# A change to a kernel

A Trainium2 kernel in raw Bass. Each change is traced through the code before it is run; then its result is given, and at the end why.

## The inputs

From the reference program:

~~~python
kernel_name = 'mk_seq_postln_d1_jaxref_r4_f0de2a'
~~~

The reference program's inputs, by name, type and shape:

~~~text
L0_attn_x: float32 [4, 1024, 256]
L0_attn_time_decay: float32 [256]
L0_attn_time_mix_k: float32 [256]
L0_attn_time_mix_v: float32 [256]
L0_attn_time_mix_r: float32 [256]
L0_attn_time_mix_g: float32 [256]
L0_attn_W_r: float32 [256, 256]
L0_attn_W_k: float32 [256, 256]
L0_attn_W_v: float32 [256, 256]
L0_attn_W_g: float32 [256, 256]
L0_attn_W_o: float32 [256, 256]
L0_attn_ln_gamma: float32 [256]
L0_attn_ln_beta: float32 [256]
L0_ffn_w_gate: float32 [704, 256]
L0_ffn_w_up: float32 [704, 256]
L0_ffn_w_down: float32 [256, 704]
~~~

## The kernel

This version passes the check below. Parts that the changes do not touch are left out, as marked.

~~~python
from contextlib import ExitStack
import concourse.bass as bass
from concourse import mybir
F32 = mybir.dt.float32
F32R = mybir.dt.float32r
I32 = mybir.dt.int32
ALU = mybir.AluOpType
ACT = mybir.ActivationFunctionType
AX = mybir.AxisListType
P = 128
B, T, C = 4, 1024, 256
HEADS, D = 16, 16
HID = 704
BLK = 16
KC = C // P
TPB = T // P
MID = P // 2 - 1
NH = (HID + P - 1) // P
HPAD = NH * P
HH = HID // 2
# ... lines 21 to 25 left out
BELOW = 1.0 - 2.0 ** -23
R, V, G, K = range(4)
# ... lines 28 to 34 stand in the diff
        self.b, self.c, self.back = b, c, back
# ... lines 36 to 41 stand in the diff
    if isinstance(value, int) and value <= 0:
        return
    eng.wait_ge(sem, value)
def tile_at(b, c):
    def tile(lag):
        if isinstance(b, int):
            g = b * TPB + c - lag
            return Tile(g // TPB, g % TPB) if 0 <= g < B * TPB else None
        return Tile(b, (c - lag) % TPB, (c - lag) // TPB)
    return tile
def run_tiles(eng, step, looped, ahead=0, early=None):
    def whole(tile, c=None):
        step(tile)
        if early and c is not None:
            early(c)
    for c in range(TPB):
        whole(tile_at(0, c), c)
    last = B - 1 if ahead else B
    if looped:
        with eng.Fori(1, last) as b:
            for c in range(TPB):
                whole(tile_at(b, c))
    else:
        for g in range(TPB, last * TPB):
# ... lines 66 to 71 stand in the diff
        run(False)
    with eng.If(too_fast == 1):
        run(True)
def build(nc, x, time_decay, mix_k, mix_v, mix_r, mix_g, w_r, w_k, w_v, w_g, w_o, gamma, beta,
          w_gate, w_up, w_down, out):
    with ExitStack() as ctx:
        def sb(name, shape, dt=F32):
            return ctx.enter_context(nc.sbuf_tensor(name, shape, dt))[:]
        def sem(name):
            return ctx.enter_context(nc.semaphore(name))
        bank = [ctx.enter_context(nc.psum_tensor(f"bank{i}", [P, 512], F32))[:] for i in range(8)]
        B_T, B_PA, B_PB, B_S0, B_S1, B_O, B_GATE, B_UP = bank
        w_bank = (B_GATE, B_UP)
        ident = sb("ident", [P, P])
# ... lines 86 to 102 left out
        ipow_t = sb("ipow_t", [P, KC, P])
        ipow = sb("ipow", [P, C])
# ... lines 105 to 109 left out
        late = sb("late", [P, 4 * HID + HH])
        gu_in = late[:, 0:2 * NH * C].rearrange("p (i j c) -> p i j c", i=2, j=NH)
        hid, h_grid, h_mag = (late[:, i * HID:(i + 1) * HID] for i in range(3))
        sig_h = late[:, 3 * HID:4 * HID].rearrange("p (a n) -> p a n", a=2)
        late_down = sb("late_down", [P, KC * HID])
        down_in = late_down.rearrange("p (m n) -> p m n", m=KC)
        y_out = late_down[:, 2 * C:4 * C].rearrange("p (a n) -> p a n", a=2)
# ... lines 117 to 122 stand in the diff
        x_tok = sb("x_tok", [P, XR, C])
        xb = sb("xb", [P, 2, C])
        x_t = sb("x_t", [P, 2, KC, P + 1])
# ... lines 126 to 138 left out
        s_half = sb("s_half", [P, KC, 2 * D])
        state = sb("state", [P, 2, KC, 2 * D])
# ... lines 141 to 147 stand in the diff
        scan_carry = scores[:, 0, 5, 0:KC * D]
        select_row = scores[:, 0, 6, 0:D]
# ... lines 150 to 154 left out
        x_grid = sb("x_grid", [P, C])
        x_mag = sb("x_mag", [P, C])
        x_scale = sb("x_scale", [P, C // BLK])
# ... lines 158 to 164 stand in the diff
        hq_t = sb("hq_t", [P, 2, NH, P])
        q_grid = hq
        q_mag = hq_t.rearrange("p a j n -> p a (j n)")
        small_in, w_loaded, gate_loaded, ffn_loaded = (
            sem("small_in"), sem("w_loaded"), sem("gate_loaded"), sem("ffn_loaded"))
# ... lines 170 to 172 left out
        w_tr, w_moved = sem("w_tr"), sem("w_moved")
        q_step = [sem(f"q_step{i}") for i in range(2)]
        q_ready = sem("q_ready")
        tabs_moved = sem("tabs_moved")
        zeroed = sem("zeroed")
# ... lines 178 to 182 left out
        x_tr, r_v_done, g_k_done, v_tr, s_done = (sem("x_tr"), sem("r_v_done"), sem("g_k_done"),
                                                 sem("v_tr"), sem("s_done"))
        o_done, u_done, wo_done, xq_tr, gu_done = (sem("o_done"), sem("u_done"), sem("wo_done"),
                                                  sem("xq_tr"), sem("gu_done"))
        h_tr, down_done = sem("h_tr"), sem("down_done")
        x_moved, x_t_ready, rv_ready, sg_ready, v_tok_ready = (
            sem("x_moved"), sem("x_t_ready"), sem("rv_ready"), sem("sg_ready"), sem("v_tok_ready"))
        r_par_ready = sem("r_par_ready")
        tanh_ready, x1_ready, x_norm_ready = sem("tanh_ready"), sem("x1_ready"), sem("x_norm_ready")
        x_rstd, y_rstd = sem("x_rstd"), sem("y_rstd")
        x_mean, y_mean = sem("x_mean"), sem("y_mean")
        s_moved, sig_ready, xq_t_ready, h_t_ready = (sem("s_moved"), sem("sig_ready"),
                                                    sem("xq_t_ready"), sem("h_t_ready"))
# ... lines 196 to 199 left out
        shifted, mixed, kd_ready, attn_ready, s_added, s_half_ready = (
            sem("shifted"), sem("mixed"), sem("kd_ready"), sem("attn_ready"), sem("s_added"),
            sem("s_half_ready"))
# ... lines 203 to 209 stand in the diff
        out_rows = out.rearrange("b (c p) f -> (b c) p f", p=P)
        def heads(ap):
# ... lines 212 to 217 left out
        def blocks(ap, n):
            return ap.rearrange("p (a k) -> p a k", a=n)
        def per_block(ap, n):
            return ap[:, 0:n].unsqueeze(2).broadcast_to([ap.shape[0], n, BLK])
        pieces = []
# ... lines 223 to 229 left out
        def _(sp):
# ... lines 231 to 238 left out
            for c in range(2):
                sp.dma_start(x_tok[:, c, :], x_rows[c]).then_inc(x_in[c], 16)
            for i, w in enumerate([w_r, w_v, w_g, w_k, w_o]):
                sp.dma_start(w_in[:, i], w.rearrange("(m p) c -> p m c", p=P)).then_inc(w_loaded, 16)
            full = (NH - 1) * P
            for i, w in enumerate([w_gate, w_up]):
                sp.dma_start(gu_in[:, i, 0:NH - 1], w[0:full, :].rearrange("(m p) c -> p m c", p=P)
                             ).then_inc((gate_loaded, ffn_loaded)[i], 16)
                sp.dma_start(gu_in[0:HID - full, i, NH - 1], w[full:HID, :]
                             ).then_inc((gate_loaded, ffn_loaded)[i], 16)
            sp.dma_start(down_in, w_down.rearrange("(m p) c -> p m c", p=P)).then_inc(ffn_loaded, 16)
            def step(tile):
                t = tile(-2)
# ... lines 252 to 258 stand in the diff
                                 ).then_inc(y_stored[t.c % 2], 16)
            run_tiles(sp, step, False, ahead=2)
            for i in range(2):
                sp.wait_ge(y_stored[i], 16 * B * TPB // 2 + 1)
        @blk.gpsimd
        def _(pool):
# ... lines 265 to 301 left out
            def mask(t, q):
                wait(pool, s_moved, t.count(QUADS, q + 1))
                a = scores[:, t.c % 2, 4 * q:4 * q + 4, :]
                g.affine_select(out=a, in_=a, compare_op=ALU.is_ge, fill=0.0, base=0,
# ... lines 306 to 324 stand in the diff
                if t is not None:
# ... lines 326 to 331 left out
                    rstd_of(t, 1, general)
# ... lines 333 to 339 stand in the diff
                    nb = HID // BLK
                    g.tensor_tensor(blocks(hq[:, t.c % 2, 0:HID], nb), blocks(h_grid, nb),
                                    per_block(h_scale, nb), ALU.mult).then_inc(hq_ready, 1)
                t = tile(1)
                if t is not None:
                    wait(pool, sg_ready, t.count(1, 1))
# ... lines 346 to 351 left out
                    mask(t, 3)
# ... lines 353 to 361 stand in the diff
                rows, cols = w.shape
                a = q_grid[0:rows, n % 2, 0:cols]
                pool.wait_ge(q_step[n % 2], QN * (n // 2 + 1))
# ... lines 365 to 377 stand in the diff
            def run(general):
# ... lines 379 to 385 stand in the diff
        def _(act):
# ... lines 387 to 389 left out
            act.wait_ge(edecay_done, 1)
# ... lines 391 to 398 stand in the diff
                s.copy(half_decay[rows], B_S0[rows, 0:C].rearrange("p (k n) -> p k n", k=KC)[:, :, rows]
                       ).then_inc(tabs_moved, 1)
            act.wait_ge(zeroed, 2)
            for i in range(5):
                act.wait_ge(w_tr, i + 1)
# ... lines 404 to 425 stand in the diff
                wait(act, o_done, t.count(1, -1))
                src = (B_S0, B_S1)[q % 2].rearrange("p (h n) -> p h n", h=4)
                s.copy(scores[:, t.c % 2, 4 * q:4 * q + 4, :], src).then_inc(s_moved, 1)
            def gate(t, i):
                wait(act, gu_done, t.count(2, i + 1))
                wait(act, hid_step, t.count(2, i - 1))
                s.activation(sig_h[:, i], B_GATE[:, 0:HH], ACT.Silu).then_inc(sig_ready, 1)
            def normalised(dst, src, i, sem):
                s.activation(dst, src, ACT.Identity, bias=nmr[:, i:i + 1], scale=rstd[:, i:i + 1]
# ... lines 435 to 450 stand in the diff
                    s.copy(xq_hi[:, t.c % 2], B_T[:, 0:C].rearrange("p (k n) -> p k n", k=KC)
                           ).then_inc(xq_copied, 1)
                t = tile(1)
                if t is not None:
                    wait(act, r_v_done, t.count(1, 1))
                    wait(act, o_used, t.count(1, -3))
                    s.copy(rv[:, t.c % 4].rearrange("p a k n -> p (a k n)"), B_PA).then_inc(rv_ready, 1)
                    if not general:
                        wait(act, s_done, t.count(QUADS, -QUADS))
                        for par in range(2):
                            s.activation(r_par[:, t.c % 2, :, par],
                                         B_PA[:, 0:C].rearrange("p (k n) -> p k n", k=KC),
                                         ACT.Copy, scale=parity[:, par:par + 1]
                                         ).then_inc(r_par_ready, 1)
# ... lines 465 to 469 left out
                    s.activation(sig_g[:, t.c % 2], sig_g[:, t.c % 2], ACT.Copy, bias=0.5, scale=0.5
                                 ).then_inc(sg_ready, 1)
                t = None if general else tile(2)
# ... lines 473 to 493 stand in the diff
                    wait(act, u_used, t.count(1, -3))
                    s.copy(v_tok[:, t.c % 4], B_T[:, 0:C]).then_inc(v_tok_ready, 1)
                t = None if general else tile(2)
# ... lines 497 to 506 stand in the diff
                    s.copy(hq_t[:, t.c % 2, 0:4], B_PA.rearrange("p (h n) -> p h n", h=4)
                           ).then_inc(h_t_ready, 1)
                    s.copy(hq_t[:, t.c % 2, 4:6], B_PB[:, 0:256].rearrange("p (h n) -> p h n", h=2)
# ... lines 510 to 526 stand in the diff
                mm = t_.matmul(B_S0[:, k * P:(k + 1) * P], block, diag[:, k],
                               start=True, stop=True)
            mm.then_inc(block_mm, 1)
            pe.wait_ge(w_loaded, 16 * 5)
            def room(n):
                wait(pe, w_moved, n - 1)
            for n in range(5):
                room(n)
                for k in range(KC):
                    for m in range(KC):
                        mm = t_.transpose(w_bank[n % 2][:, k * C + m * P:k * C + (m + 1) * P],
                                          w_in[:, n, m, k * P:(k + 1) * P], ident)
                mm.then_inc(w_tr, 1)
            def turn_gate_up(m):
                pe.wait_ge(q_ready, 3 * (m + 1))
                n = 5 + 4 * m
                for k in range(KC):
                    for lo, hi in ((0, 4), (4, NH)):
                        room(n)
                        for j in range(lo, hi):
                            rows = min(P, HID - j * P)
                            mm = t_.transpose(w_bank[n % 2][:, (j - lo) * P:(j - lo) * P + rows],
                                              gu_in[0:rows, m, j, k * P:(k + 1) * P],
                                              ident[0:rows, 0:rows])
                        mm.then_inc(w_tr, 1)
                        n += 1
            def turn_down():
                pe.wait_ge(q_ready, len(pieces))
                for j in range(NH):
                    n = 13 + j
                    room(n)
                    rows = min(P, HID - j * P)
                    for m in range(KC):
# ... lines 560 to 572 stand in the diff
                if half == 0:
                    wait(pe, rv_ready, t.count(1, 1))
                    wait(pe, r_par_ready, t.count(2, 2))
                wait(pe, s_moved, t.count(QUADS, 2 * half))
                for hf in range(KC):
                    for i in range(2):
                        q = 2 * half + i
                        rows = slice(32 * q, 32 * q + 32)
                        mm = t_.matmul((B_S0, B_S1)[i][:, hf * 256:hf * 256 + 256],
# ... lines 582 to 586 left out
            def sums_of(t):
# ... lines 588 to 599 left out
                if t.c:
                    wait(pe, state_ready, t.affine(TPB - 1, t.c))
                    for hf in range(KC):
                        for p in range(4):
                            rows = slice(32 * p, 32 * p + 32)
# ... lines 605 to 607 left out
            def outs_of(t):
                wait(pe, s_masked, t.count(QUADS, QUADS))
                for i in range(4):
                    hf, par = i // 2, i % 2
                    for q in range(QUADS):
                        row = 32 * q
                        h = 8 * hf + 2 * q + par
                        mm = t_.matmul(B_O[row:row + 32, hf * P:(hf + 1) * P],
                                       kd[:, t.c % 4, 32 * h:32 * h + 32], scores[:, t.c % 2, 4 * q + i],
# ... lines 617 to 626 stand in the diff
                    parts = [(x, w, k) for x, w in ((xq_hi, gu_hi), (xq_hi, gu_lo), (xq_lo, gu_hi))
                             for k in range(KC)]
                    for n, (x, w, k) in enumerate(parts):
                        mm = t_.matmul(b[:, 0:HH], x[:, t.c % 2, k], w[:, k, o + i * HH:o + (i + 1) * HH],
# ... lines 631 to 639 stand in the diff
                wait(pe, sg_ready, t.count(1, 0))
                wait(pe, kd_ready, t.count(1, 0))
                for i in (R, V):
                    for m in range(KC):
                        for k in range(KC):
                            o = (i * KC + m) * P
                            mm = t_.matmul(B_PA[:, o:o + P], proj_t[:, i, k, m * P:(m + 1) * P],
                                           mix[:, t.c % 2, i, k], start=(k == 0), stop=(k == KC - 1))
                mm.then_inc(r_v_done, 1)
            def project_g_k(t, general):
# ... lines 650 to 653 left out
                if general:
                    for m in range(KC):
                        for k in range(KC):
                            mm = t_.matmul(B_PB[:, C + m * P:C + (m + 1) * P],
                                           proj_t[:, K, k, m * P:(m + 1) * P],
                                           mix[:, t.c % 2, K, k], start=(k == 0), stop=(k == KC - 1))
                else:
                    for k in range(KC):
                        mm = t_.matmul(B_PB[:, C:2 * C], mix[:, t.c % 2, K, k], proj_t[:, K, k],
                                       start=(k == 0), stop=(k == KC - 1))
                mm.then_inc(g_k_done, 1)
            def spread_heads(t):
                for hf in range(KC):
                    with pe.Fori(0, D) as j:
                        wait(pe, rv_ready, t.count(1, 1))
                        pe.wait_ge(scan_step, t.count(SCAN * KC * D, SCAN * D * hf) + SCAN * j + 2)
                        for b, i in ((B_S0, 1), (B_S1, 0)):
# ... lines 671 to 707 stand in the diff
                    project_r_v(t, general)
# ... lines 709 to 714 left out
                    scores_of(t, 0)
# ... lines 716 to 729 stand in the diff
                    mm.then_inc(v_tr, 1)
# ... lines 731 to 754 stand in the diff
                            wait(pe, h_t_ready, t.count(2, 1 + j // 4))
                        mm = t_.matmul(B_PA[:, 0:C], hq_t[:, t.c % 2, j], down_t[:, j],
                                       start=(j == 0), stop=(j == NH - 1))
# ... lines 758 to 764 stand in the diff
            def settle_dve():
# ... lines 766 to 769 left out
            def grid(k, src, dst, nb, scale, inv, mag, sem, at):
                rows = src.shape[0]
                s3, d3, m = blocks(src, nb), blocks(dst, nb), mag[0:rows, 0:nb * BLK]
                sc, iv = scale[0:rows, 0:nb], inv[0:rows, 0:nb]
                if k:
                    wait(dve, sem, at(k))
                if k == 0:
                    ins = v.tensor_reduce(sc, s3, AX.X, ALU.max, apply_absolute_value=True)
                elif k == 1:
                    ins = v.tensor_scalar(sc, sc, 1.0 / 6.0, 1e-12, ALU.mult, ALU.max)
                elif k == 2:
                    ins = v.reciprocal(iv, sc)
                elif k == 3:
                    ins = v.scalar_tensor_tensor(d3, s3, -BELOW, per_block(inv[0:rows], nb),
                                                 ALU.mult, ALU.mult)
                elif k == 4:
                    ins = v.tensor_scalar(m.bitcast(I32), dst.bitcast(I32), TWO_UP, ROUND_UP,
                                          ALU.bitwise_and, ALU.bitwise_or)
                elif k == 5:
                    ins = v.scalar_tensor_tensor(dst, m, ROUND, dst, ALU.max, ALU.add)
                else:
                    ins = v.scalar_tensor_tensor(dst, m, ROUND, dst, ALU.max, ALU.subtract)
                ins.then_inc(sem, 1)
# ... lines 793 to 800 left out
            first = block.rearrange("p (a b i) -> p b a i", b=2, i=D)[:, :, :, 0]
# ... lines 802 to 812 left out
            for k in range(KC):
                v.tensor_tensor_scan(pow_t[:, k], tab_decay[:, k:k + 1].broadcast_to([P, P]),
                                     zeros, inv_up[:, k:k + 1], ALU.mult, ALU.add
                                     ).then_inc(tab_step, 1)
            dve.wait_ge(tab_step, 7)
            v.reciprocal(ipow_t, pow_t).then_inc(tab_step, 1)
# ... lines 819 to 855 stand in the diff
                if k == 0:
# ... lines 857 to 860 left out
                else:
                    v.tensor_scalar(veps[:, n:n + 1], mv[:, n, 1:2], EPS, None, ALU.add
                                    ).then_inc(sem, 1)
            def scan_heads(t):
# ... lines 865 to 867 left out
                for hf in range(KC):
# ... lines 869 to 871 left out
                    with dve.Fori(0, D) as j:
# ... lines 873 to 884 left out
                        v.tensor_tensor_scan(scan_state, decay[:, hf:hf + 1].broadcast_to([P, P]),
                                             scan_kv, carry, ALU.mult, ALU.add
# ... lines 887 to 891 left out
                        dve.wait_ge(scan_step, done + SCAN * j + 6)
# ... lines 893 to 899 stand in the diff
                    if i == 0:
                        wait(dve, shifted, t0.count(1, 1))
                        wait(dve, r_v_done, t0.count(1, -1))
                        wait(dve, g_k_done, t0.count(1, -1))
                    for k in range(KC):
                        ins = v.scalar_tensor_tensor(
                            mix[:, t0.c % 2, i, k], shift[:, t0.c % 2, k], mu[:, i, k:k + 1],
# ... lines 907 to 912 stand in the diff
                        wait(dve, hid_step, t6.count(2, 2))
                        wait(dve, hq_ready, t6.count(1, 0))
                    grid(k, hid, h_grid, HID // BLK, h_scale, h_inv, h_mag, hquant_step,
                         lambda i: t6.count(QN, i))
                def xgrid(k):
                    if t4 is None:
                        return
# ... lines 920 to 926 stand in the diff
                        if k == 0:
                            wait(dve, wo_done, t4.count(1, 1))
                        norm(k, B_GATE[:, 0:C], 0, ln_step, t4, 1)
                def norm2(k):
                    if t4 is not None:
                        if k == 0:
                            wait(dve, ln_step, t4.count(LN, 5))
                        norm(k, u, 1, ln_step, t4, 6)
                def norm3(k):
                    if t7 is not None:
                        if k == 0:
                            wait(dve, ln2_step, t7.count(LN2, 1))
# ... lines 939 to 962 left out
                if moves:
                    part = B_O[:, 256:256 + 4 * D].rearrange("p (k n) -> p k n", k=KC)
                    wait(dve, state_ready, t4.affine(TPB - 1, t4.c))
                    if t4.c == 0:
                        v.tensor_copy(s_part, part).then_inc(s_added, 1)
# ... lines 968 to 971 left out
                if moves:
                    wait(dve, s_added, t4.affine(TPB - 1, t4.c + 1))
                    v.tensor_tensor(s_half, s_part, half_decay, ALU.mult).then_inc(s_half_ready, 1)
                if moves:
                    nt = t4.c + 1
                    wait(dve, s_half_ready, t4.affine(TPB - 1, t4.c + 1))
                    v.tensor_tensor(state[:, nt % 2], s_half, half_decay, ALU.mult
                                    ).then_inc(state_ready, 1)
# ... lines 980 to 986 stand in the diff
                norm3(1)
                norm1(0)
                if t5 is not None:
                    wait(dve, xq_copied, t5.count(1, 1))
                    wait(dve, gu_done, t5.count(2, -2))
                    v.tensor_tensor(xq_lo[:, t5.c % 2],
                                    B_T[:, 0:C].rearrange("p (k n) -> p k n", k=KC),
                                    xq_hi[:, t5.c % 2].bitcast(F32), ALU.subtract
                                    ).then_inc(xq_t_ready, 1)
# ... lines 996 to 1016 left out
                if t1 is not None:
# ... lines 1018 to 1020 left out
                    if general:
                        v.tensor_copy(kd[:, t1.c % 4, 0:C], B_PB[:, C:2 * C]).then_inc(kd_ready, 1)
                    else:
                        v.tensor_tensor(heads(kd[:, t1.c % 4]),
                                        B_PB[:, C:2 * C].rearrange("p (a b i) -> p a b i", b=2, i=D),
                                        ipow.rearrange("p (a b i) -> p a b i", b=2, i=D), ALU.mult
                                        ).then_inc(kd_ready, 1)
# ... lines 1028 to 1031 left out
                for k in range(QN):
                    xgrid(k)
# ... lines 1034 to 1040 stand in the diff
                    v.tensor_reduce(select_row, ident.rearrange("p (h j) -> p j h", j=D), AX.X,
# ... lines 1042 to 1050 stand in the diff
        "L0_attn_time_mix_r", "L0_attn_time_mix_g", "L0_attn_W_r", "L0_attn_W_k", "L0_attn_W_v",
        "L0_attn_W_g", "L0_attn_W_o", "L0_attn_ln_gamma", "L0_attn_ln_beta", "L0_ffn_w_gate",
# ... lines 1053 to 1065 left out
    for i, (shape, dtype) in enumerate(_OUTS):
# ... lines 1067 to 1072 left out
~~~

## The check

Each version is built for the chip and then run in the instruction-level simulator with its race detector on. The run must end, and the outputs must be finite and agree with the reference within bounds. A version can fail by a data race, a semaphore race, a deadlock, NaN or inf, wrong values, a read of memory that it has not written, or a refusal by the build. The simulator fills memory that was never written with NaN and refuses most reads of bytes that still belong to an earlier tile.

## Change 1, to the kernel above

~~~diff
--- before.py
+++ after.py
@@ -28,7 +28,8 @@
 XR = 8
 SAFE_DECAY = 1.0
 SCAN = 6
-LAG_MAX = 7
+FFN = 3
+LAG_MAX = 7 + FFN
 TAB, LN, LN2, QN = 10, 8, 4, 7
 class Tile:
     def __init__(self, b, c, back=0):
@@ -36,6 +37,8 @@
     def count(self, per_tile, more):
         value = self.affine(per_tile * TPB, per_tile * self.c + more)
         return min(value, per_tile * B * TPB) if isinstance(value, int) else value
+    def first(self):
+        return isinstance(self.b, int) and self.b == 0 and self.c == 0
     def affine(self, per_batch, more):
         return self.b * per_batch + (more + per_batch * self.back)
 def wait(eng, sem, value):
@@ -66,6 +69,8 @@
             whole(tile_at(g // TPB, g % TPB))
     for c in range((B - last) * TPB + LAG_MAX):
         whole(tile_at(last, c))
+def turn_at(stage, general):
+    return 0 if general else (3, 6, 7)[stage]
 def either_path(eng, flag, run):
     too_fast = eng.value_load(flag[0:1, 0:1], min_val=0, max_val=1)
     with eng.If(too_fast == 0):
@@ -117,6 +122,7 @@
         u2 = late_down[:, 4 * C:5 * C]
         gu_hi = sb("gu_hi", [P, KC, 2 * HID], F32R)
         gu_lo = sb("gu_lo", [P, KC, 2 * HID], F32R)
+        gu_full = sb("gu_full", [P, KC, HID])
         down_t = sb("down_t", [P, NH, C])
         q_inv = sb("q_inv", [P, 4, HPAD // BLK])
         q_scale = sb("q_scale", [P, 4, HPAD // BLK])
@@ -141,7 +147,7 @@
         attn = sb("attn", [P, 2, KC, P])
         u1 = sb("u1", [P, C])
         u = sb("u", [P, C])
-        x1 = sb("x1", [P, 4, C])
+        x1 = sb("x1", [P, TPB, C])
         select = scores[:, 0, 7]
         scan_sum = scores[:, 0, 0:KC]
         scan_kv, scan_state, scan_out = (scores[:, 0, KC + i] for i in range(3))
@@ -158,7 +164,7 @@
         h_scale = sb("h_scale", [P, HID // BLK])
         x_inv = sb("x_inv", [P, C // BLK])
         h_inv = sb("h_inv", [P, HID // BLK])
-        xq = sb("xq", [P, 2, C])
+        xq = sb("xq", [P, TPB, C])
         xq_hi = sb("xq_hi", [P, 2, KC, P], F32R)
         xq_lo = sb("xq_lo", [P, 2, KC, P], F32R)
         hq = sb("hq", [P, 2, HPAD])
@@ -203,7 +209,7 @@
         ln_step, xquant_step, hid_step, hquant_step, ln2_step = (
             sem("ln_step"), sem("xquant_step"), sem("hid_step"), sem("hquant_step"), sem("ln2_step"))
         y_ready, xq_copied = sem("y_ready"), sem("xq_copied")
-        gu_hi_ready = sem("gu_hi_ready")
+        gu_hi_ready, gu_lo_ready = sem("gu_hi_ready"), sem("gu_lo_ready")
         x_in = [sem(f"x_in{i}") for i in range(XR)]
         y_stored = [sem(f"y_stored{i}") for i in range(2)]
         x_rows = x.rearrange("b (c p) f -> (b c) p f", p=P)
@@ -252,7 +258,7 @@
                 if t is not None:
                     wait(sp, xb_ready, t.count(1, 1 - XR))
                     sp.dma_start(x_tok[:, t.c, :], x_rows[t.count(1, 0)]).then_inc(x_in[t.c], 16)
-                t = tile(7)
+                t = tile(7 + FFN)
                 if t is not None:
                     wait(sp, y_ready, t.count(1, 1))
                     sp.dma_start(out_rows[t.count(1, 0)], y_out[:, t.c % 2, :]
@@ -306,19 +312,25 @@
                                 pattern=[[0, 4], [1, P]], channel_multiplier=-1
                                 ).then_inc(s_masked, 1)
             def step(tile, general):
+                ffn = 0 if general else FFN
                 t = tile(0)
                 if t is not None:
                     wait(pool, x_t_ready, t.count(1, 1))
                     wait(pool, mixed, t.count(4, -4))
                     g.tensor_tensor(shift[:, t.c % 2], x_t[:, t.c % 2, :, 0:P],
                                     x_t[:, t.c % 2, :, 1:P + 1], ALU.subtract).then_inc(shifted, 1)
+                    if not general and t.b == 0 and t.c:
+                        for n in (0, 1) if t.c == 1 else (t.c,):
+                            dequantize(n)
+                        if t.c == len(pieces) - 1:
+                            pad_hidden()
                 t = tile(4)
                 if t is not None:
                     wait(pool, x_in[t.c], t.affine(16, 16))
                     wait(pool, ln_step, t.count(LN, 5 - 2 * LN))
                     g.tensor_tensor(xb[:, t.c % 2], x_tok[:, t.c], beta_b, ALU.add
                                     ).then_inc(xb_ready, 1)
-                t = tile(7)
+                t = tile(7 + ffn)
                 if t is not None:
                     rstd_of(t, 2, general)
                 t = tile(4)
@@ -333,7 +345,7 @@
                 t = None if general else tile(2)
                 if t is not None:
                     mask(t, 1)
-                t = tile(6)
+                t = tile(6 + ffn)
                 if t is not None:
                     wait(pool, hquant_step, t.count(QN, QN))
                     wait(pool, h_tr, t.count(1, -1))
@@ -353,9 +365,9 @@
                 t = tile(4)
                 if t is not None:
                     wait(pool, xquant_step, t.count(QN, QN))
-                    wait(pool, xq_tr, t.count(1, -1))
+                    wait(pool, xq_tr, t.count(1, 1 - TPB))
                     nb = C // BLK
-                    g.tensor_tensor(blocks(xq[:, t.c % 2], nb), blocks(x_grid, nb),
+                    g.tensor_tensor(blocks(xq[:, t.c], nb), blocks(x_grid, nb),
                                     per_block(x_scale, nb), ALU.mult).then_inc(xq_ready, 1)
             def dequantize(n):
                 w = pieces[n]
@@ -365,13 +377,15 @@
                 nb = cols // BLK
                 g.tensor_tensor(blocks(w, nb), blocks(a, nb),
                                 per_block(q_scale[0:rows, n % 4], nb), ALU.mult).then_inc(q_ready, 1)
+            def pad_hidden():
+                pool.wait_ge(q_ready, len(pieces))
+                g.memset(hq[:, :, HID:HPAD], 0.0).then_inc(zeroed, 1)
+                pool.wait_ge(zeroed, 3)
             def early(c):
-                for n in ((0, 1, 2), (3, 4), (5,), (6, 7))[c] if c < 4 else ():
-                    dequantize(n)
-                if c == 4:
-                    pool.wait_ge(q_ready, len(pieces))
-                    g.memset(hq[:, :, HID:HPAD], 0.0).then_inc(zeroed, 1)
-                    pool.wait_ge(zeroed, 3)
+                if c == 0:
+                    for n in range(len(pieces)):
+                        dequantize(n)
+                    pad_hidden()
             pool.wait_ge(zeroed, 2)
             pool.wait_ge(small_in, 16 * 7)
             pool.wait_ge(tab_step, TAB)
@@ -379,7 +393,8 @@
                 if general:
                     g.memset(pow_t, 1.0).then_inc(pow_reset, 1)
                     pool.wait_ge(pow_reset, 1)
-                run_tiles(pool, lambda tile: step(tile, general), general, early=early)
+                run_tiles(pool, lambda tile: step(tile, general), general,
+                          early=early if general else None)
             pool.wait_ge(flag_ready, 2)
             either_path(pool, flag, run)
         @blk.scalar
@@ -391,8 +406,17 @@
             s.activation(decay, edecay, ACT.Exp, scale=-1.0).then_inc(decay_done, 1)
             act.wait_ge(exceeds_ready, 2)
             s.activation(tab_decay, edecay_min, ACT.Exp, scale=-1.0).then_inc(decay_done, 1)
+            def move_x(t):
+                wait(act, x_tr, t.count(1, 1))
+                wait(act, mixed, t.count(4, -4))
+                s.copy(x_t[:, t.c % 2, :, 1:P + 1],
+                       B_T[:, 0:C].rearrange("p (k n) -> p k n", k=KC)).then_inc(x_moved, 1)
+                wait(act, x_moved, t.count(1, 1))
+                prev = x_t[:, t.c % 2, :, 2:3] if t.c == 0 else x_t[:, (t.c + 1) % 2, :, P:P + 1]
+                s.copy(x_t[:, t.c % 2, :, 0:1], prev).then_inc(x_t_ready, 1)
+            move_x(Tile(0, 0))
             act.wait_ge(ipow_tr, 1)
-            s.copy(ipow, B_T[:, 0:C]).then_inc(tabs_moved, 1)
+            s.copy(ipow, B_O[:, 0:C]).then_inc(tabs_moved, 1)
             act.wait_ge(block_mm, 1)
             for p in range(4):
                 rows = slice(32 * p, 32 * p + 32)
@@ -404,22 +428,25 @@
                 s.copy(proj_t[:, i].rearrange("p k c -> p (k c)"), w_bank[i % 2]).then_inc(w_moved, 1)
             def move_gate_up(m):
                 n = 5 + 4 * m
+                wait(act, gu_lo_ready, KC * m)
                 for k in range(KC):
                     for lo, hi in ((0, 512), (512, HID)):
                         act.wait_ge(w_tr, n + 1)
-                        s.copy(gu_hi[:, k, m * HID + lo:m * HID + hi], w_bank[n % 2][:, 0:hi - lo]
-                               ).then_inc(gu_hi_ready, 1)
-                        act.wait_ge(w_moved, n + 1)
+                        cols = slice(m * HID + lo, m * HID + hi)
+                        s.copy(gu_hi[:, k, cols], w_bank[n % 2][:, 0:hi - lo]).then_inc(gu_hi_ready, 1)
+                        s.copy(gu_full[:, k, lo:hi], w_bank[n % 2][:, 0:hi - lo]
+                               ).then_inc(w_moved, 1)
                         n += 1
             def move_down():
                 for j in range(NH):
                     act.wait_ge(w_tr, 13 + j + 1)
                     rows = min(P, HID - j * P)
                     s.copy(down_t[0:rows, j], w_bank[(13 + j) % 2][0:rows, 0:C]).then_inc(w_moved, 1)
-            def early(c):
-                if c in (2, 3):
-                    move_gate_up(c - 2)
-                if c == 4:
+            def early(c, general):
+                for m in range(2):
+                    if c == turn_at(m, general):
+                        move_gate_up(m)
+                if c == turn_at(2, general):
                     move_down()
             def score(t, q):
                 wait(act, s_done, t.count(QUADS, q + 1))
@@ -435,16 +462,11 @@
                              ).then_inc(sem, 1)
             def step(tile, general):
                 o_used, u_used = (attn_ready, attn_ready) if general else (o_done, u_done)
+                ffn = 0 if general else FFN
                 t = tile(0)
-                if t is not None:
-                    wait(act, x_tr, t.count(1, 1))
-                    wait(act, mixed, t.count(4, -4))
-                    s.copy(x_t[:, t.c % 2, :, 1:P + 1],
-                           B_T[:, 0:C].rearrange("p (k n) -> p k n", k=KC)).then_inc(x_moved, 1)
-                    wait(act, x_moved, t.count(1, 1))
-                    prev = x_t[:, t.c % 2, :, 2:3] if t.c == 0 else x_t[:, (t.c + 1) % 2, :, P:P + 1]
-                    s.copy(x_t[:, t.c % 2, :, 0:1], prev).then_inc(x_t_ready, 1)
-                t = tile(5)
+                if t is not None and not t.first():
+                    move_x(t)
+                t = tile(5 + ffn)
                 if t is not None:
                     wait(act, xq_tr, t.count(1, 1))
                     wait(act, gu_done, t.count(2, -2))
@@ -473,21 +495,21 @@
                 if t is not None:
                     score(t, 0)
                     score(t, 1)
-                t = tile(7)
+                t = tile(7 + ffn)
                 if t is not None:
                     wait(act, rstd2_ready, t.count(1, 1))
                     wait(act, y_stored[t.c % 2], t.affine(16 * TPB // 2, 16 * (t.c // 2) + 1))
                     normalised(y_out[:, t.c % 2], u2, 2, y_ready)
-                t = tile(5)
+                t = tile(5 + ffn)
                 if t is not None:
                     gate(t, 0)
                 t = tile(4)
                 if t is not None:
                     wait(act, x_norm_ready, t.count(1, 1))
                     wait(act, ln_step, t.count(LN, LN))
-                    wait(act, ln2_step, t.count(LN2, 1 - 4 * LN2))
-                    wait(act, xquant_step, t.count(QN, 4 - 4 * QN))
-                    normalised(x1[:, t.c % 4], u, 1, x1_ready)
+                    wait(act, ln2_step, t.count(LN2, 1 - TPB * LN2))
+                    wait(act, xquant_step, t.count(QN, 4 - TPB * QN))
+                    normalised(x1[:, t.c], u, 1, x1_ready)
                 t = tile(1)
                 if t is not None:
                     wait(act, v_tr, t.count(1, 1))
@@ -497,10 +519,10 @@
                 if t is not None:
                     score(t, 2)
                     score(t, 3)
-                t = tile(5)
+                t = tile(5 + ffn)
                 if t is not None:
                     gate(t, 1)
-                t = tile(6)
+                t = tile(6 + ffn)
                 if t is not None:
                     wait(act, h_tr, t.count(1, 1))
                     wait(act, down_done, t.count(1, -1))
@@ -510,17 +532,28 @@
                            ).then_inc(h_t_ready, 1)
             act.wait_ge(flag_ready, 2)
             either_path(act, flag, lambda general: run_tiles(
-                act, lambda tile: step(tile, general), general, early=early))
+                act, lambda tile: step(tile, general), general,
+                early=lambda c: early(c, general)))
         @blk.tensor
         def _(pe):
             t_ = nc.tensor
+            def transpose_x(t, general):
+                wait(pe, x_in[t.c], t.affine(16, 16))
+                wait(pe, x_moved, t.count(1, 0))
+                wait(pe, v_tok_ready, t.count(1, -1))
+                wait(pe, xq_t_ready, t.count(1, -5 - (0 if general else FFN)))
+                for k in range(KC):
+                    mm = t_.transpose(B_T[:, k * P:(k + 1) * P],
+                                      x_tok[:, t.c, k * P:(k + 1) * P], ident)
+                mm.then_inc(x_tr, 1)
             pe.wait_ge(const_step, 6)
+            transpose_x(Tile(0, 0), False)
             pe.wait_ge(exceeds_ready, 1)
             t_.matmul(B_PB[0:1, 0:KC], ones[:, 0:1], exceeds, start=True, stop=True
                       ).then_inc(exceeds_sum, 1)
             pe.wait_ge(tab_step, 8)
             for k in range(KC):
-                mm = t_.transpose(B_T[:, k * P:(k + 1) * P], ipow_t[:, k], ident)
+                mm = t_.transpose(B_O[:, k * P:(k + 1) * P], ipow_t[:, k], ident)
             mm.then_inc(ipow_tr, 1)
             pe.wait_ge(tab_step, TAB)
             for k in range(KC):
@@ -560,13 +593,16 @@
                         mm = t_.transpose(w_bank[n % 2][0:rows, m * P:(m + 1) * P],
                                           down_in[:, m, j * P:j * P + rows], ident)
                     mm.then_inc(w_tr, 1)
-            def early(c):
-                if c in (2, 3):
-                    turn_gate_up(c - 2)
-                if c == 4:
-                    pe.wait_ge(ln_step, 4)
-                    turn_down()
-                    pe.wait_ge(w_moved, 13 + NH)
+            def early(c, general):
+                for stage, turn in enumerate((lambda: turn_gate_up(0), lambda: turn_gate_up(1),
+                                              turn_down)):
+                    if c == turn_at(stage, general):
+                        if c >= 4:
+                            pe.wait_ge(ln_step, LN * (c - 4) + 4)
+                        turn()
+                        pe.wait_ge(w_moved, (9, 13, 13 + NH)[stage])
+                        if stage == 2:
+                            pe.wait_ge(gu_lo_ready, 4)
             pe.wait_ge(w_moved, 5)
             pe.wait_ge(tabs_moved, 5)
             def scores_of(t, half):
@@ -617,10 +653,10 @@
                                        start=(t.c == 0 and i == 0), stop=(par == 1),
                                        skip_group_check=True)
                 mm.then_inc(o_done, 1)
-            def gate_up(t, i):
+            def gate_up(t, i, ffn):
                 if i == 0:
                     wait(pe, xq_t_ready, t.count(1, 1))
-                    wait(pe, ln_step, t.count(LN, LN + 4))
+                    wait(pe, ln_step, t.count(LN, LN * (1 + ffn) + 4))
                 wait(pe, sig_ready, t.count(2, i))
                 wait(pe, hid_step, t.count(2, i))
                 for b, o in ((B_GATE, 0), (B_UP, HID)):
@@ -631,9 +667,10 @@
                                        start=(n == 0), stop=(n == len(parts) - 1))
                 mm.then_inc(gu_done, 1)
             def project_r_v(t, general):
+                ffn = 0 if general else FFN
                 wait(pe, mixed, t.count(4, 4))
-                wait(pe, ln2_step, t.count(LN2, 1 - 6 * LN2))
-                wait(pe, h_t_ready, t.count(2, -10))
+                wait(pe, ln2_step, t.count(LN2, 1 - (6 + ffn) * LN2))
+                wait(pe, h_t_ready, t.count(2, -10 - 2 * ffn))
                 wait(pe, rv_ready, t.count(1, 0))
                 if not general:
                     wait(pe, r_par_ready, t.count(2, 0))
@@ -671,37 +708,31 @@
                             mm = t_.matmul(b[:, 0:P], select, rv[:, t.c % 4, i, hf], start=True, stop=True)
                         mm.then_inc(spread, 1)
             def step(tile, general):
+                ffn = 0 if general else FFN
                 t = tile(4)
                 if t is not None and general:
                     spread_heads(t)
                 t = tile(0)
-                if t is not None:
-                    wait(pe, x_in[t.c], t.affine(16, 16))
-                    wait(pe, x_moved, t.count(1, 0))
-                    wait(pe, v_tok_ready, t.count(1, -1))
-                    wait(pe, xq_t_ready, t.count(1, -5))
-                    for k in range(KC):
-                        mm = t_.transpose(B_T[:, k * P:(k + 1) * P],
-                                          x_tok[:, t.c, k * P:(k + 1) * P], ident)
-                    mm.then_inc(x_tr, 1)
+                if t is not None and not t.first():
+                    transpose_x(t, general)
                 t = tile(4)
                 if t is not None:
                     wait(pe, attn_ready, t.count(1, 1))
-                    wait(pe, sig_ready, t.count(2, -2))
+                    wait(pe, sig_ready, t.count(2, -2 - 2 * ffn))
                     wait(pe, ln_step, t.count(LN, 4 - LN))
                     for k in range(KC):
                         mm = t_.matmul(B_GATE[:, 0:C], attn[:, t.c % 2, k], proj_t[:, 4, k],
                                        start=(k == 0), stop=(k == KC - 1))
                     mm.then_inc(wo_done, 1)
-                t = tile(5)
+                t = tile(5 + ffn)
                 if t is not None:
                     wait(pe, xq_ready, t.count(1, 1))
-                    wait(pe, v_tok_ready, t.count(1, 4))
+                    wait(pe, v_tok_ready, t.count(1, 4 + ffn))
                     wait(pe, xq_t_ready, t.count(1, 0))
-                    wait(pe, x_moved, t.count(1, 6))
+                    wait(pe, x_moved, t.count(1, 6 + ffn))
                     for k in range(KC):
                         mm = t_.transpose(B_T[:, k * P:(k + 1) * P],
-                                          xq[:, t.c % 2, k * P:(k + 1) * P], ident)
+                                          xq[:, t.c, k * P:(k + 1) * P], ident)
                     mm.then_inc(xq_tr, 1)
                 t = tile(1)
                 if t is not None:
@@ -716,14 +747,14 @@
                 t = None if general else tile(3)
                 if t is not None:
                     outs_of(t)
-                t = tile(5)
-                if t is not None:
-                    gate_up(t, 0)
+                t = tile(5 + ffn)
+                if t is not None:
+                    gate_up(t, 0, ffn)
                 t = tile(1)
                 if t is not None:
                     wait(pe, rv_ready, t.count(1, 1))
                     wait(pe, x_moved, t.count(1, 2))
-                    wait(pe, xq_t_ready, t.count(1, -3))
+                    wait(pe, xq_t_ready, t.count(1, -3 - ffn))
                     wait(pe, v_tok_ready, t.count(1, 0))
                     for k in range(KC):
                         mm = t_.transpose(B_T[:, k * P:(k + 1) * P], rv[:, t.c % 4, 1, k], ident)
@@ -731,24 +762,24 @@
                 t = None if general else tile(2)
                 if t is not None:
                     scores_of(t, 1)
-                t = tile(5)
-                if t is not None:
-                    gate_up(t, 1)
-                t = tile(6)
+                t = tile(5 + ffn)
+                if t is not None:
+                    gate_up(t, 1, ffn)
+                t = tile(6 + ffn)
                 if t is not None:
                     wait(pe, hq_ready, t.count(1, 1))
-                    wait(pe, rv_ready, t.count(1, 6))
+                    wait(pe, rv_ready, t.count(1, 6 + ffn))
                     if not general:
-                        wait(pe, r_par_ready, t.count(2, 12))
-                    wait(pe, sg_ready, t.count(1, 6))
-                    wait(pe, kd_ready, t.count(1, 6))
+                        wait(pe, r_par_ready, t.count(2, 12 + 2 * ffn))
+                    wait(pe, sg_ready, t.count(1, 6 + ffn))
+                    wait(pe, kd_ready, t.count(1, 6 + ffn))
                     wait(pe, ln2_step, t.count(LN2, 1 - LN2))
                     for j in range(NH):
                         b = B_PA if j < 4 else B_PB
                         mm = t_.transpose(b[:, (j % 4) * P:(j % 4 + 1) * P],
                                           hq[:, t.c % 2, j * P:(j + 1) * P], ident)
                     mm.then_inc(h_tr, 1)
-                t = tile(6)
+                t = tile(6 + ffn)
                 if t is not None:
                     for j in range(NH):
                         if j in (0, 4):
@@ -758,7 +789,8 @@
                     mm.then_inc(down_done, 1)
             pe.wait_ge(flag_ready, 2)
             either_path(pe, flag, lambda general: run_tiles(
-                pe, lambda tile: step(tile, general), general, early=early))
+                pe, lambda tile: step(tile, general), general,
+                early=lambda c: early(c, general)))
         @blk.vector
         def _(dve):
             v = nc.vector
@@ -819,37 +851,34 @@
             for k in range(KC):
                 v.tensor_scalar(diag[:, k], ident, pow_up[:, k, P // 2 - 1:P // 2], None, ALU.mult
                                 ).then_inc(tab_step, 1)
-            def weights(*which):
-                for k in range(QN):
-                    for n in which:
-                        w = pieces[n]
-                        rows, cols = w.shape
-                        if k == 0:
-                            wait(dve, q_ready, n - 3)
-                        if k == 3:
-                            wait(dve, q_ready, n - 1)
-                        grid(k, w, q_grid[0:rows, n % 2, 0:cols], cols // BLK, q_scale[:, n % 4],
-                             q_inv[:, n % 4], q_mag[:, n % 2], q_step[n % 2],
-                             lambda i: QN * (n // 2) + i)
+            def quantize(n, k):
+                w = pieces[n]
+                rows, cols = w.shape
+                if k == 0:
+                    wait(dve, q_ready, n - 3)
+                    if n in (0, 3):
+                        dve.wait_ge(*((gate_loaded, 16 * 2), (ffn_loaded, 16 * 3))[n // 3])
+                if k == 3:
+                    wait(dve, q_ready, n - 1)
+                grid(k, w, q_grid[0:rows, n % 2, 0:cols], cols // BLK, q_scale[:, n % 4],
+                     q_inv[:, n % 4], q_mag[:, n % 2], q_step[n % 2], lambda i: QN * (n // 2) + i)
             def low_parts(m):
-                for n in range(4 * m, 4 * m + 4):
-                    k, part = n % 4 // 2, n % 2
-                    lo, hi = m * HID + 512 * part, m * HID + (HID if part else 512)
-                    dve.wait_ge(gu_hi_ready, n + 1)
-                    v.tensor_tensor(gu_lo[:, k, lo:hi], w_bank[(n + 1) % 2][:, 0:hi - lo],
-                                    gu_hi[:, k, lo:hi].bitcast(F32), ALU.subtract
-                                    ).then_inc(w_moved, 1)
-            def early(c):
+                dve.wait_ge(w_moved, 9 + 4 * m)
+                for k in range(KC):
+                    cols = slice(m * HID, (m + 1) * HID)
+                    v.tensor_tensor(gu_lo[:, k, cols], gu_full[:, k],
+                                    gu_hi[:, k, cols].bitcast(F32), ALU.subtract
+                                    ).then_inc(gu_lo_ready, 1)
+            def early(c, general):
                 if c == 0:
-                    dve.wait_ge(ffn_loaded, 16 * 3)
-                    weights(2, 3)
-                if c == 1:
-                    weights(4, 5)
-                if c == 2:
-                    low_parts(0)
-                    weights(6, 7)
-                if c == 3:
-                    low_parts(1)
+                    dve.wait_ge(tabs_moved, 5)
+                    for n in range(0, len(pieces) if general else 2, 2):
+                        for k in range(QN):
+                            quantize(n, k)
+                            quantize(n + 1, k)
+                for m in range(2):
+                    if c == (0 if general else (4, 7)[m]):
+                        low_parts(m)
             def norm(k, src, n, sem, t, first):
                 if k:
                     wait(dve, sem, t.count(LN if n < 2 else LN2, first + k - 1))
@@ -893,7 +922,9 @@
                         v.tensor_tensor(scan_sum[:, hf], scan_sum[:, hf], scan_out, ALU.add
                                         ).then_inc(scan_step, 1)
             def step(tile, general):
-                t0, t1, t4, t5, t6, t7 = (tile(lag) for lag in (0, 1, 4, 5, 6, 7))
+                ffn = 0 if general else FFN
+                t0, t1, t4 = (tile(lag) for lag in (0, 1, 4))
+                t5, t6, t7 = (tile(lag + ffn) for lag in (5, 6, 7))
                 def mix_of(i):
                     if t0 is None:
                         return
@@ -907,6 +938,8 @@
                             x_t[:, t0.c % 2, k, 1:P + 1], ALU.mult, ALU.add)
                     ins.then_inc(mixed, 1)
                 def hgrid(k):
+                    if not general and t0 is not None and t0.b == 0 and 0 < t0.c < len(pieces) - 1:
+                        quantize(t0.c + 1, k)
                     if t6 is None:
                         return
                     if k == 0:
@@ -920,7 +953,7 @@
                     if k == 0:
                         wait(dve, x1_ready, t4.count(1, 1))
                         wait(dve, xq_ready, t4.count(1, 0))
-                    grid(k, x1[:, t4.c % 4], x_grid, C // BLK, x_scale, x_inv, x_mag, xquant_step,
+                    grid(k, x1[:, t4.c], x_grid, C // BLK, x_scale, x_inv, x_mag, xquant_step,
                          lambda i: t4.count(QN, i))
                 def norm1(k):
                     if t4 is not None:
@@ -980,7 +1013,7 @@
                 if t7 is not None:
                     wait(dve, down_done, t7.count(1, 1))
                     wait(dve, y_ready, t7.count(1, 0))
-                    v.tensor_tensor(u2, B_PA[:, 0:C], x1[:, t7.c % 4], ALU.add).then_inc(ln2_step, 1)
+                    v.tensor_tensor(u2, B_PA[:, 0:C], x1[:, t7.c], ALU.add).then_inc(ln2_step, 1)
                 hgrid(1)
                 norm3(0)
                 hgrid(2)
@@ -1034,7 +1067,6 @@
                 gated(1)
             dve.wait_ge(small_in, 16 * 7)
             dve.wait_ge(zeroed, 2)
-            dve.wait_ge(tabs_moved, 5)
             def run(general):
                 if general:
                     dve.wait_ge(w_tr, 5)
@@ -1042,9 +1074,8 @@
                                     ALU.add).then_inc(select_step, 1)
                     dve.wait_ge(select_step, 1)
                     v.memset(scan_sum, 0.0).then_inc(scan_step, 1)
-                dve.wait_ge(gate_loaded, 16 * 2)
-                weights(0, 1)
-                run_tiles(dve, lambda tile: step(tile, general), general, early=early)
+                run_tiles(dve, lambda tile: step(tile, general), general,
+                          early=lambda c: early(c, general))
             dve.wait_ge(flag_ready, 2)
             either_path(dve, flag, run)
 _INS = ["L0_attn_x", "L0_attn_time_decay", "L0_attn_time_mix_k", "L0_attn_time_mix_v",
~~~

### Trace

1. Hunks in order.
 - Constants: `FFN = 3`, `LAG_MAX` 10, `Tile.first`, `turn_at` giving (3, 6, 7), or 0 on the general path.
 - SBUF: new `gu_full`; `x1` goes 4 to 8 slots, `xq` 2 to 8. New semaphore `gu_lo_ready`.
 - SP: stores at lag 10.
 - Pool: dequantizing moves into steps 1..7; `pad_hidden`; lags 9 and 10; `xq` indexing.
 - ScalarE: `move_x(Tile(0, 0))` before the tables; `ipow` read from `B_O`; `gu_full` copies; later turns and lags.
 - TensorE: `transpose_x` in the prologue; `ipow_t` turned into `B_O`; counts shifted by `ffn`.
 - VectorE: `quantize` inside `hgrid`; `low_parts` reads `gu_full`; the `tabs_moved` wait moves into `early(0)`.

2. Space. Growth is 5632 + 4096 + 6144 = 15872 bytes per partition. Several allocations are left out, so the exact total cannot be formed. The printed large buffers, with ordinary sizes for the hidden ones, come to roughly 185 KB against about 208 KiB usable, so no overflow is indicated.

3. Prologue. TensorE waits `const_step` 6 and `x_in[0]` 16; the other counts are zero or negative and return. It writes `B_T` and raises `x_tr` to 1. ScalarE waits `exceeds_ready` 2, then `x_tr` 1. Could these lock? TensorE's `exceeds` matmul comes after the transpose and needs nothing from `move_x`, so both advance. Column 0 of `x_t` is copied after `x_moved` 1. `step` skips tile 0 through `t.first()` on both engines and both paths, so nothing is counted twice. The producer of `ident` is left out, as is its place within `const_step`.

4. `B_O`. The `ipow_t` transposes write columns 0:256, and ScalarE copies them before `tabs_moved` 1. TensorE waits `tabs_moved` 5 before any tile, which orders the bank. Do the written bits harm tile 0? `outs_of` has `start=(t.c == 0 and i == 0)` for all four quadrants. As the Trainium skill's PSUM page says, such a start clears the whole bank on the quadrants it writes, so old `ipow` is overwritten. State sums sit from column 256, outside the new write.

5. The moved VectorE wait. Step 0 now may run before `tabs_moved` 5. The printed step-0 work mixes from `x_t` and `shift`; `ipow` is first needed at step 1, and `early(0)` waits before that. On the general path `select_row` still waits `w_tr` 5, which follows the TensorE table work in program order. Whether `mix` or `shift` shares bytes with a table is in left-out lines.

6. Weight pieces, fast path. `q_ready` counts 3, 6, then `len(pieces)`; the old grouping shows eight pieces. VectorE does 0 and 1 in `early(0)`, then piece c+1 during step c for c = 1..6. Pool does 0 and 1 at step 1, 2 at step 2, and 7 at step 7.
 - Step 3: piece 4 at k = 0 needs `q_ready` 1; at k = 3 it needs 3, which Pool supplies at step 2.
 - Step 6: piece 7 needs 6 at k = 3, supplied at step 5.
 - Pool step 7 needs `q_step[1]` 28, supplied by VectorE step 6.
 No cycle appears. Loads are covered: `gate_loaded` 32 before piece 0, `ffn_loaded` 48 before piece 3.

7. Overlays. `q_grid` is `hq`, `q_mag` is `hq_t`; the last piece is quantized in step 6. `hq` data is written at lag 9, and `pad_hidden` at step 7 waits for all pieces first. `gu_in` is read last by the turn after step 6, while `sig_h` and `hid` start at step 8 behind `gu_done`. `u2` and `y_out` over `late_down` begin at step 10, after `turn_down`. All ordered.

8. Turns. After step 3 `B_GATE` is unused by `Wo`, which starts at step 4; `turn_gate_up(0)` takes n = 5..8 and TensorE waits `w_moved` 9. After step 6 it waits `ln_step` 20, tile 2's fourth count; after step 7, 28, tile 3's. Those are the latest `Wo` readers. ScalarE's second move waits `gu_lo_ready` 2, from VectorE `early(4)`, which waits `w_moved` 9 from ScalarE `early(3)`. VectorE `early(7)` waits 13. TensorE then waits 19 and `gu_lo_ready` 4. No loop closes.

9. `gu_full` and the lost `gu_hi_ready` wait. Each bank gets two ScalarE reads, with `w_moved` on the second. Is the first also done? The PSUM page calls ScalarE's queue strict FIFO; that alone states dispatch, and the Trainium skill does not spell out completion of the earlier copy. The two copies stream the same element counts on one pipeline, first one first, so an overtaking `w_moved` is hard to construct. This is a small residue. `gu_full` columns 0:512 and 512:704 are both filled before VectorE reads them, and overwriting waits `gu_lo_ready` 2.

10. `B_T` at fast step s. `transpose_x` waits `xq_t_ready` s-8, covering tile s-9, and `v_tok_ready` s-1, covering tile s-2. The `xq` turn of t = s-8 waits `v_tok_ready` t+7 = s-1 and `x_moved` t+9 = s+1. The v turn of t = s-1 waits `xq_t_ready` t-6 = s-7. Each matches the previous user; at the tail `count` clamps to 32.

11. Other banks. `Wo` of t = s-4 waits `sig_ready` 2t-8, covering gate tile s-9. `gate_up` of t = s-8 waits `ln_step` 8t+36, the fourth count of tile s-4. `project_r_v` of t = s-1 waits `ln2_step` 4(t-9)+1, the `u2` read of tile s-10, and `h_t_ready` 2(t-8). The hidden transpose of t = s-9 waits `rv_ready` t+9 = s, `r_par_ready` 2t+18, and `kd_ready` t+9. All line up.

12. Rings. `x1` for g waits `ln2_step` 4(g-8)+1; that `u2` runs at step g+2 and the write is at g+4. `xq` waits `xq_tr` g-7, done at step g. The pairs of `xq_hi` still wait `gu_done` 2t-2.

13. General path. `turn_at` is 0, so all engines process every weight after step 0. VectorE quantizes eight, Pool dequantizes eight, then `low_parts` 0 and 1 interleave with the ScalarE moves through `gu_lo_ready` 2. SP still stores at lag 10: ScalarE step s needs tile s-9 stored, done in SP step s+1, whose load needs `xb_ready` s-4, from step s-1. No deadlock. `LAG_MAX` 10 drains all tiles.

14. Weighing. No printed line fails. The riskiest new access is the reuse of `gu_full` and the late weight turns in `B_GATE`, closed by `wait(act, gu_lo_ready, KC * m)` and `pe.wait_ge(ln_step, LN * (c - 4) + 4)`. What remains is a hidden alias exposed by the earlier step 0, which would be a race. The forecast is a pass.

Verdict before the run: it passes the check (chance of passing: 82 in 100).

### Result

The version was refused by the build.

~~~text
negative_wait: it waits on a semaphore against a negative constant, or a register that may be negative, for which a chip waits for ever: leave such a wait out: ['Activation_tmp_3930', 'Activation_tmp_3935', 'Activation_tmp_3991', 'Activation_tmp_3994', 'Activation_tmp_4042', 'Activation_tmp_4045', 'Activation_tmp_4093', 'Activation_tmp_4096', 'Pool_tmp_1534'
loaded_wait: it waits on a semaphore against a value that is loaded from memory and that nothing bounds; a chip waits for ever on a negative one: load it with value_load(min_val=, max_val=), which asserts them, or wait against max(value, 0): ['Activation_tmp_3930', 'Activation_tmp_3935', 'Activation_tmp_3991', 'Activation_tmp_3994', 'Activation_tmp_4042', 'Activation_tmp_4045', 'Activation_tmp_4093', 'Activation_tmp_4096', 'Pool_tmp_1534'
~~~

## Trying a fix

No trace step found this. The message, cut inside its Pool list, names waits with a negative register value, and repeats the names under `loaded_wait`. Only the general path has a register `b`, from 1. At lag 4 with `c` 0 to 3, `tile_at` gives `t.c` 4 to 7 and `back` -1, so at `b` = 1 `count` is `per_tile * t.c + more`. The changed `1 - TPB * LN2` gives -15, -11, -7, -3, and `4 - TPB * QN` gives -24, -17, -10, -3: eight waits, as many as the Activation names. Pool's `1 - TPB` gives -3, -2, -1, 0. `wait` skips only integers. The repair must keep register counts nonnegative. The old distances of 4 and 2 tiles do so and are stricter; clamping would need register arithmetic.

~~~diff
--- before.py
+++ after.py
@@ -366,5 +366,5 @@
                 if t is not None:
                     wait(pool, xquant_step, t.count(QN, QN))
-                    wait(pool, xq_tr, t.count(1, 1 - TPB))
+                    wait(pool, xq_tr, t.count(1, 1 - (2 if general else TPB)))
                     nb = C // BLK
                     g.tensor_tensor(blocks(xq[:, t.c], nb), blocks(x_grid, nb),
@@ -508,6 +508,7 @@
                     wait(act, x_norm_ready, t.count(1, 1))
                     wait(act, ln_step, t.count(LN, LN))
-                    wait(act, ln2_step, t.count(LN2, 1 - TPB * LN2))
-                    wait(act, xquant_step, t.count(QN, 4 - TPB * QN))
+                    ring = 4 if general else TPB
+                    wait(act, ln2_step, t.count(LN2, 1 - ring * LN2))
+                    wait(act, xquant_step, t.count(QN, 4 - ring * QN))
                     normalised(x1[:, t.c], u, 1, x1_ready)
                 t = tile(1)
~~~

At `b` = 1 the smallest general counts become 1 for `ln2_step`, 4 for `xquant_step` and 3 for `xq_tr`. They are the distances of the passing kernel, whose general lags are unchanged but for SP's store at lag 10, so no cycle should arise, and they cover the wider rings. The fast path keeps 8 slots and integer counts. The refusal came before any run, so a race in the moved weight work or a hidden alias could still show; space does not change. Chance of passing: 80 in 100.

The patched version passed the check.

The pass confirms that all general-path waits are now accepted and the program runs to the right values; no chip ran it. The patch cures the fault but orders more than needed: in the general loop writes again wait as for 4 `x1` and 2 `xq` slots, giving up the slack of eight there. The fast path keeps it. The Pool and ScalarE edits ran only together, and the printed code shows no other wait whose register count the change makes negative.

## Why change 1 failed

The deciding rule is in the message: a wait against "a register that may be negative" is refused, because a chip waits for ever on it. The guard `isinstance(value, int) and value <= 0` drops a wait while the kernel is being built, so it never sees the value of a register.

Before the change the same three waits were safe in the loop through their short distances alone: at the first trip their smallest counts were 1, 4 and 3. The eight-slot distances ask for a tile before the first one in the first four unrolled steps of that trip. On the fast path the batch is an integer, and there such a wait is rightly left out.

On a chip. The build refuses this version, so no program exists and nothing reaches a chip.

The trace in hindsight. Step 12 checked the `x1` and `xq` rings with a global tile number g, which is fast-path arithmetic: 4(g-8)+1 and g-7 were matched to their readers, and nothing was said of small g, where both are negative. Step 13 then treated the general path without evaluating either count in the loop. Step 3's remark that zero or negative counts return holds there, since `Tile(0, 0)` has integer `b`, but no step asked whether it holds for a register. Step 1 listed Pool's `xq` hunk as indexing alone and passed over its changed wait, and it named none of the changed `x1` waits on ScalarE.

The printed code showed it: the `isinstance` test in `wait`, `Fori(1, last)`, and `Tile(b, (c - lag) % TPB, (c - lag) // TPB)`, evaluated at b = 1 in the first step of the body. Step 13's "No deadlock" and step 14's "No printed line fails" were therefore unfounded. The doubt of step 9 over the two ScalarE copies concerns lines that the patched version leaves as they were, and that version passes.

To carry over. When a change lowers a wait's offset, as a deeper ring does, evaluate the count at the first trip of a register loop, in the step where it is smallest; a guard that skips non-positive Python integers does not cover a register.
